# Attention P·V and softmax row sums rebuilt on 32-column TensorE tiles, with V stored without its ones columns and the reciprocal path double-buffered

A Trainium2 kernel in raw Bass for eight cores, reviewed for correctness before it was run.

## The reference

~~~python
import numpy as np
import jax
import jax.numpy as jnp
def _softmax(x, axis=-1):
    return jax.nn.softmax(x, axis=axis)
def _gelu(x):
    return jax.nn.gelu(x, approximate=True)
def _silu(x):
    return jax.nn.silu(x)
def _sigmoid(x):
    return jax.nn.sigmoid(x)
def _layernorm(x, axis=-1, eps=1e-5):
    m = jnp.mean(x, axis=axis, keepdims=True)
    v = jnp.var(x, axis=axis, keepdims=True)
    return (x - m) / jnp.sqrt(v + eps)
def _scatter_add(tgt, idx, src, axis=0):
    return tgt.at[idx].add(src)
def _segment_sum(src, seg, n):
    return jax.ops.segment_sum(src, seg, n)
kernel_name = 'mk_sandwich_d1_jaxref_1024_826f98'
def setup_inputs(seed: int = 0):
    np.random.seed(seed)
    _w = jnp.asarray
    def _L0_attn_setup():
        import math
        import jax, jax.numpy as jnp
        import numpy as np
        N_HEAD = 16
        STEP_DIM = 4
        def _make_mask(T):
            m = jnp.tril(jnp.ones((T, T), dtype=jnp.float32))
            cols = jnp.arange(T)
            keep_col = cols % STEP_DIM != STEP_DIM - 1
            return m * keep_col[None, :].astype(jnp.float32)
        key = jax.random.key(seed)
        ks = jax.random.split(key, 9)
        B, T, C = (2, 2048, 1024)
        s = 1.0 / math.sqrt(C)
        return {'x': jax.random.normal(ks[0], (B, T, C), dtype=jnp.float32), 'Wq': jax.random.normal(ks[1], (C, C), dtype=jnp.float32) * s, 'bq': jnp.zeros((C,), dtype=jnp.float32), 'Wk': jax.random.normal(ks[2], (C, C), dtype=jnp.float32) * s, 'bk': jnp.zeros((C,), dtype=jnp.float32), 'Wv': jax.random.normal(ks[3], (C, C), dtype=jnp.float32) * s, 'bv': jnp.zeros((C,), dtype=jnp.float32), 'Wp': jax.random.normal(ks[4], (C, C), dtype=jnp.float32) * s, 'bp': jnp.zeros((C,), dtype=jnp.float32)}
    _L0_attn_in = _L0_attn_setup()
    def _L0_ffn_setup():
        import jax, jax.numpy as jnp
        import numpy as np
        NUM_OPS, B, T, D = (8, 8, 512, 1024)
        key = jax.random.key(seed)
        k1, k2, k3, k4 = jax.random.split(key, 4)
        x = jax.random.normal(k1, (B, T, D), dtype=jnp.float32)
        W = jax.random.normal(k2, (NUM_OPS, D, D), dtype=jnp.float32) * 0.02
        b = jnp.zeros((NUM_OPS, D), dtype=jnp.float32)
        logits = 0.001 * jax.random.normal(k3, (NUM_OPS,), dtype=jnp.float32)
        u = jax.random.uniform(k4, (NUM_OPS,), dtype=jnp.float32, minval=1e-06, maxval=1.0 - 1e-06)
        return {'x': x, 'W': W, 'b': b, 'logits': logits, 'u': u}
    _L0_ffn_in = _L0_ffn_setup()
    _d = {
        "L0_attn_x": _L0_attn_in["x"],
        "L0_attn_Wq": _L0_attn_in["Wq"],
        "L0_attn_bq": _L0_attn_in["bq"],
        "L0_attn_Wk": _L0_attn_in["Wk"],
        "L0_attn_bk": _L0_attn_in["bk"],
        "L0_attn_Wv": _L0_attn_in["Wv"],
        "L0_attn_bv": _L0_attn_in["bv"],
        "L0_attn_Wp": _L0_attn_in["Wp"],
        "L0_attn_bp": _L0_attn_in["bp"],
        "L0_ffn_W": _L0_ffn_in["W"],
        "L0_ffn_b": _L0_ffn_in["b"],
        "L0_ffn_logits": _L0_ffn_in["logits"],
        "L0_ffn_u": _L0_ffn_in["u"],
    }
    _x0 = _d["L0_attn_x"]
    _d["L0_attn_x"] = jax.random.normal(jax.random.fold_in(jax.random.key(seed), 1), (4, 4096, 1024), dtype=_x0.dtype)
    del _x0
    return _d
def reference(L0_attn_x, L0_attn_Wq, L0_attn_bq, L0_attn_Wk, L0_attn_bk, L0_attn_Wv, L0_attn_bv, L0_attn_Wp, L0_attn_bp, L0_ffn_W, L0_ffn_b, L0_ffn_logits, L0_ffn_u):
    def _L0_attn_ref(x, Wq, bq, Wk, bk, Wv, bv, Wp, bp):
        import math
        import jax, jax.numpy as jnp
        import numpy as np
        N_HEAD = 16
        STEP_DIM = 4
        def _make_mask(T):
            m = jnp.tril(jnp.ones((T, T), dtype=jnp.float32))
            cols = jnp.arange(T)
            keep_col = cols % STEP_DIM != STEP_DIM - 1
            return m * keep_col[None, :].astype(jnp.float32)
        B, T, C = x.shape
        H = N_HEAD
        D = C // H
        def heads(y):
            return y.reshape(B, T, H, D).transpose(0, 2, 1, 3)
        q = heads(x @ Wq + bq)
        k = heads(x @ Wk + bk)
        v = heads(x @ Wv + bv)
        att = jnp.einsum('bhtd,bhsd->bhts', q, k) * (1.0 / math.sqrt(D))
        mask = _make_mask(T)
        att = jnp.where(mask[None, None, :, :] == 0, -jnp.inf, att)
        att = jax.nn.softmax(att, axis=-1)
        y = jnp.einsum('bhts,bhsd->bhtd', att, v)
        y = y.transpose(0, 2, 1, 3).reshape(B, T, C)
        return y @ Wp + bp
    def _L0_ffn_ref(x, W, b, logits, u):
        import jax, jax.numpy as jnp
        import numpy as np
        NUM_OPS, B, T, D = (8, 8, 512, 1024)
        gumbel = -jnp.log(-jnp.log(u))
        idx = jnp.argmax(jax.nn.log_softmax(logits) + gumbel)
        out = jnp.einsum('btd,de->bte', x, W[idx]) + b[idx]
        return out
    x = L0_attn_x
    x = x + _layernorm(_L0_attn_ref(_layernorm(x, axis=-1), L0_attn_Wq, L0_attn_bq, L0_attn_Wk, L0_attn_bk, L0_attn_Wv, L0_attn_bv, L0_attn_Wp, L0_attn_bp), axis=-1)
    x = x + _layernorm(_L0_ffn_ref(_layernorm(x, axis=-1), L0_ffn_W, L0_ffn_b, L0_ffn_logits, L0_ffn_u), axis=-1)
    return x
~~~

## The kernel before

This version passed the check below.

Parts that the change does not touch are left out, as marked.

~~~python
import numpy as np
import ml_dtypes
import concourse.bass as bass
import concourse.mybir as mybir
from concourse.bass_utils import run_bass_kernel_spmd
from concourse.bass_core_rust import IndirectOffsetOnAxis
F32 = mybir.dt.float32
BF16 = mybir.dt.bfloat16
I32 = mybir.dt.int32
AF = mybir.ActivationFunctionType
ALU = mybir.AluOpType
AX = mybir.AxisListType
B, T, C, H, D = 4, 4096, 1024, 16, 64
KT = 3072
TQ = 2048
NT = 4
EPS = 1e-5
SBUF_LOW = 2176
SBUF_HIGH = 229368
LOG8 = float(np.log(8.0))
BAND = 86
N0 = [0, 84, 170, 256, 340, 426]
DIAG = [[0], [1], [2, 5], [3, 4]]
# ... lines 24 to 41 left out
STEPS = []
FIRST, LAST = [], []
# ... lines 44 to 48 left out
NP = len(STEPS) // 2
BASE = [FIRST[8 * t] for t in range(NT)]
COUNT = [LAST[8 * t + 7] + 1 - FIRST[8 * t] for t in range(NT)]
# ... lines 52 to 74 left out
def post_units():
# ... lines 76 to 82 left out
    return mid, end
def spread(units, first, count):
    total = sum(unit_us(u) for u in units)
    out, done = {}, 0.0
# ... lines 87 to 122 left out
TILES = token_tiles()
Q_TILE = [6, 10, 20, 30]
KV_TILE = [0, 3, 14, 17, 24, 27, 34, 37]
def make_order():
# ... lines 127 to 166 left out
    for u, x in end.items():
# ... lines 168 to 185 left out
        elif u[0] == "O":
# ... lines 187 to 189 left out
            if u[2] == 1:
                z_free = x + 1.2 + 5.6 * late
                dve.append((x + 1.2, "zstat", u[1]))
                act.append((x + 1.2 + 4.0 * late, "zroot", u[1]))
                dve.append((x + 1.2 + 5.5 * late, "x1", u[1]))
                act.append((x + 1.2 + 10.0 * late, "x1root", u[1]))
                dve.append((x + 1.2 + 11.5 * late, "ln3", u[1]))
                sp.append((x + 1.2 + 12.5 * late, "turn", u[1]))
        elif u[0] == "F":
            late = 1.0 if x < start[4] else 0.4
            x = max(x, f_free)
            dve.append((x + 0.2, "fadd", u[1:]))
            if u[2] == 1:
                f_free = x + 1.2 + 6.1 * late
                dve.append((x + 1.2, "fstat", u[1]))
                act.append((x + 1.2 + 4.0 * late, "froot", u[1]))
                dve.append((x + 1.2 + 6.0 * late, "final", u[1]))
                sp.append((x + 1.2 + 9.0 * late, "store", u[1]))
                if u[1] + 4 < 16:
# ... lines 209 to 211 left out
    for i in range(40):
        x = ln[i]
        dve.append((x, "stats", i))
        if i < 10:
            act.append((x + 2.0, "rstd", i))
            dve.append((x + 3.3, "apply", i))
        else:
            act.append((x + 2.4, "rstd", i))
            dve.append((x + 4.3, "apply", i))
            sp.append((x + 5.3, "feature", i))
            if i + 3 < 40:
                sp.append((x + 5.4, "token", i + 3))
    sp.append((-400.0, "consts", 0))
    for i in range(10):
        sp.append((-399.0 + i, "token", i))
    sp.append((-393.5, "consts", 1))
    for i in range(3):
        sp.append((-250.0 + i, "token", 10 + i))
    dve.append((-400.0, "fixed", 0))
    act.append((-400.0, "warm", 0))
    act.append((ln[9] + 3.0, "gumbel", 0))
    dve.append((ln[9] + 12.0, "select", 0))
    dve.append((ln[39] + 4.4, "ones", 0))
    for m in range(NP):
        for a in range(2):
            x = begin[m] + 0.4 + 1.1 * a
            act.append((x, "exp", 2 * m + a))
            if masked(2 * m + a):
                pool.append((x + 1.1, "mask", 2 * m + a))
    for k in range(32):
        x = begin[LAST[k] + 2] if LAST[k] + 2 <= NP else begin[NP] + 1.0
        dve.append((x, "ycopy", k))
        sp.append((x + 1.4, "zrow", k))
        dve.append((x + 4.2, "zinv", k))
        sp.append((x + 4.6, "zout", k))
        sp.append((x + 7.6, "zback", k))
        dve.append((x + 13.5, "ynorm", k))
    pool.append((-400.0, "weights", 0))
    pool.append((end["Q", 3, 7] + 0.5, "wp", 0))
    pool.append((end["K", 7, 7] + 0.5, "wf", 0))
    pool.append((end["V", 7, 2, 1] + 0.5, "bf", 0))
    sp.append((end["V", 7, 2, 1] + 0.5, "biases", 0))
    return [sorted(q, key=lambda item: item[0]) for q in (pe, dve, act, pool, sp)]
PE_Q, DVE_Q, ACT_Q, POOL_Q, SP_Q = make_order()
def numbers(queue, *kinds):
    out = {}
    for _, kind, key in queue:
        if kind in kinds:
            out[key] = len(out) + 1
    return out
UNITS = [part[0] for _, kind, part in PE_Q if kind == "unit" and part[1] == 0]
UNIT_N = {u: i + 1 for i, u in enumerate(UNITS)}
EVD_N = numbers(DVE_Q, "evict")
EVA_N = numbers(ACT_Q, "evict")
SQ_N = numbers(DVE_Q, "square")
SQUARES = list(SQ_N)
NORM_N = numbers(DVE_Q, "norm")
MASK_N = numbers(POOL_Q, "mask")
ZADD_N = numbers(DVE_Q, "zadd")
FADD_N = numbers(DVE_Q, "fadd")
def build_nc():
    nc = bass.Bass("TRN2", target_bir_lowering=False, dynamic_dma_scratch_size=2048)
    xq_d = nc.dram_tensor("xq", [TQ, C], F32, kind="ExternalInput").ap()
    xkv_d = nc.dram_tensor("xkv", [KT, C], F32, kind="ExternalInput").ap()
    wq_d = nc.dram_tensor("wq", [C, C], F32, kind="ExternalInput").ap()
    wk_d = nc.dram_tensor("wk", [C, C], F32, kind="ExternalInput").ap()
    wv_d = nc.dram_tensor("wv", [C, C], F32, kind="ExternalInput").ap()
    wp_d = nc.dram_tensor("wp", [C, C], F32, kind="ExternalInput").ap()
    bq_d = nc.dram_tensor("bq", [128, 8], F32, kind="ExternalInput").ap()
    bk_d = nc.dram_tensor("bk", [128, 8], F32, kind="ExternalInput").ap()
    bv_d = nc.dram_tensor("bv", [1, C], F32, kind="ExternalInput").ap()
    bp_d = nc.dram_tensor("bp", [1, C], F32, kind="ExternalInput").ap()
    wf_d = nc.dram_tensor("wf", [8 * C, C], F32, kind="ExternalInput").ap()
    bf_d = nc.dram_tensor("bf", [8, C], F32, kind="ExternalInput").ap()
    lu_d = nc.dram_tensor("lu", [1, 16], F32, kind="ExternalInput").ap()
    mk_d = nc.dram_tensor("mk", [128, 6 * BAND], F32, kind="ExternalInput").ap()
    out_d = nc.dram_tensor("out", [TQ, C], F32, kind="ExternalOutput").ap()
    zscr_d = nc.dram_tensor("zscr", [32, C], F32, kind="Internal").ap()
    part = np.arange(128)
    sel_c = np.zeros((128, 32), dtype=ml_dtypes.bfloat16)
    sel_c[0:64, 0:16] = 1.0
    sel_c[64:128, 16:32] = 1.0
    cbf_c = nc.inline_tensor(
        np.concatenate([sel_c, np.full((128, 128), 1.0 / 16.0, dtype=ml_dtypes.bfloat16),
                        np.eye(128, dtype=ml_dtypes.bfloat16)], axis=1), name="c_bf").ap()
    cf = np.zeros((128, 24), dtype=np.float32)
    cf[:, 0:8] = 8 - np.arange(8)[None, :]
    cf[:, 8:16] = 128 * np.arange(8)[None, :] + part[:, None]
    for j in range(8):
        cf[:, 16 + j] = part // 32 == j % 4
    cf_c = nc.inline_tensor(cf, name="c_f").ap()
    place = {}
    top = [SBUF_LOW]
    def sb(name, shape, dt):
        size = int(np.prod(shape[1:])) * (2 if dt == BF16 else 4)
        place[name] = top[0]
        top[0] += (size + 31) // 32 * 32
        assert top[0] <= SBUF_HIGH
        return nc.alloc_sbuf_tensor_at(name, shape, dt, offset=place[name])
    def over(name, shape, dt, home, skip=0):
        return nc.alloc_sbuf_tensor_at(name, shape, dt, offset=place[home] + skip)
    Ksb = sb("Ksb", [128, 8, 8, 384], BF16)
    Vsb = sb("Vsb", [128, 24, 1040], BF16)
    QY = sb("QY", [128, NT, 8, 512], BF16)
    wkb = sb("wkb", [128, 8, C], BF16)
    wqb = sb("wqb", [128, 8, C], BF16)
    wvb = sb("wvb", [128, 8, C], BF16)
    Pr = sb("Pr", [128, 4, 2, 512], BF16)
    fmA = sb("fmA", [128, 8, 384], BF16)
    fmB = sb("fmB", [128, 8, 384], BF16)
    yev = [sb(f"yev{i}", [65, C], F32) for i in range(2)]
    zb = sb("zb", [64, C], F32)
    bvb = sb("bvb", [128, C], F32)
    ksq = sb("ksq", [128, 2048], BF16)
    mk = sb("mk_sb", [128, 6, BAND], BF16)
    ln3Tb = sb("ln3Tb", [128, 8, 128], BF16)
    cbf = sb("cbf", [128, 288], BF16)
    cfs = sb("cfs", [128, 24], F32)
    bqc = sb("bqc", [128, 8], F32)
    bkc = sb("bkc", [128, 8], F32)
    cst = sb("cst", [128, 2], F32)
    lnst = sb("lnst", [128, 2, 16], F32)
    zst = sb("zst", [128, 2, 16], F32)
    xst = sb("xst", [128, 2, 16], F32)
    fst = sb("fst", [128, 2, 16], F32)
    sml = sb("sml", [128, 4, 2], F32)
    nkm = sb("nkm", [128, 2, 8], F32)
    nqm = sb("nqm", [128, 2], F32)
    dgt = sb("dgt", [128, 4], F32)
    prodm = sb("prodm", [128, 8], BF16)
    cc = sb("cc", [128, 8], F32)
    negc = sb("negc", [128, 32], F32)
    zr = sb("zr", [128, 2, 8], F32)
    zi = sb("zi", [128, 2, 8], F32)
    lub = sb("lub", [128, 16], F32)
    gt = sb("gt", [128, 16], F32)
    gsc = sb("gsc", [128, 28], F32)
    gcol = sb("gcol", [128, 8], I32)
    gidx = sb("gidx", [128, 1], I32)
    xs_in = [over(f"xin{i}", [128, C], F32, "Vsb", 18 * 2080 + 4096 * i) for i in range(3)]
    fmQ = over("fmQ", [128, 8, 512], BF16, "Ksb", 6 * 6144)
    xs_lead = xs_in + [over(f"xq{i}", [128, C], F32, "QY", 8192 + 4096 * i) for i in range(6)] + [over("xz", [128, C], F32, "zb")]
    tok = [over(f"tok{i}", [128, C], BF16, "Ksb", 6 * 6144 + 8192 + 2048 * i) for i in range(2)]
    wpb = over("wpb", [128, 8, C], BF16, "wqb")
    wfb = over("wfb", [128, 8, C], BF16, "wkb")
    bpb = over("bpb", [128, C], F32, "wvb")
    bfb = over("bfb", [128, C], F32, "wvb", 4096)
    zf = over("zf", [128, C], F32, "wvb", 8192)
    ff = over("ff", [128, C], F32, "wvb", 12288)
    xr = [over(f"xr{i}", [128, C], F32, "fmA", 4096 * i) for i in range(3)] + [over("xr3", [128, C], F32, "ksq")]
    ln3 = over("ln3", [128, C], BF16, "bvb")
    ln3T = [over("ln3Ta", [128, 8, 128], BF16, "bvb", 2048), ln3Tb]
    fm = [fmA, fmB, fmQ]
    sps = [nc.alloc_psum_tensor(f"sps{i}", [128, 2, 512], F32) for i in range(2)]
    yab = nc.alloc_psum_tensor("yab", [128, 1024], F32)
    pj = [nc.alloc_psum_tensor(f"pj{i}", [128, 512], F32) for i in range(2)]
    def sem(name):
        return nc.alloc_semaphore(name=name)
    s_lead = [sem(f"s_lead{i}") for i in range(10)]
    s_tok = [sem(f"s_tok{i}") for i in range(3)]
    s_turnin = sem("s_turnin")
    s_feat = sem("s_feat")
    s_cbf = sem("s_cbf")
    s_const = sem("s_const")
# ... lines 376 to 382 left out
    s_fm = [sem(f"s_fm{i}") for i in range(2)]
    s_fixed = sem("s_fixed")
    s_gum = sem("s_gum")
    s_warm = sem("s_warm")
# ... lines 387 to 390 left out
    s_rstd = sem("s_rstd")
    s_apply = sem("s_apply")
    s_unit = sem("s_unit")
    s_evd = sem("s_evd")
    s_eva = sem("s_eva")
    s_sq = sem("s_sq")
    s_norm = sem("s_norm")
    s_bnd = sem("s_bnd")
    s_cmax = sem("s_cmax")
    s_clog = sem("s_clog")
    s_croot = sem("s_croot")
    s_negc = sem("s_negc")
    s_qk = sem("s_qk")
    s_exp = sem("s_exp")
    s_mask = sem("s_mask")
    s_pv = sem("s_pv")
    s_ycopy = sem("s_ycopy")
    s_zrow = [sem(f"s_zrow{i}") for i in range(2)]
    s_zinv = sem("s_zinv")
    s_zout = sem("s_zout")
    s_zback = sem("s_zback")
    s_ynorm = sem("s_ynorm")
    s_res = [sem(f"s_res{i}") for i in range(4)]
    s_zadd = sem("s_zadd")
    s_zbn = sem("s_zbn")
    s_zstat = sem("s_zstat")
    s_zlog = sem("s_zlog")
    s_zroot = sem("s_zroot")
    s_x1 = sem("s_x1")
    s_xbn = sem("s_xbn")
# ... lines 421 to 433 left out
    def evicted(u):
        if u[0] in "KQV":
            return (s_eva, EVA_N[u]) if u in EVA_N else (s_evd, EVD_N[u])
        if u[0] == "N":
            return s_norm, NORM_N[u]
# ... lines 439 to 444 left out
    def x_of(i):
        return xs_lead[i] if i < 10 else xs_in[i % 3]
    def turn_bank(i):
        return sps[i % 2][:, (i // 2) % 2, :].bitcast(BF16).rearrange("p (c f) -> p c f", c=8)
    def tensor_engine():
        PE = nc.tensor
        def wait_tiles(first, count):
            if first < 10:
                PE.wait_ge(s_feat, first + count)
            else:
                for i in (first + count - 2, first + count - 1):
                    PE.wait_ge(s_fm[i % 2], 16 * (i // 2 - 4))
        def turnin(i):
            PE.wait_ge(s_apply, i + 1)
            if i >= 4:
                PE.wait_ge(s_feat, i - 3)
            for c in range(8):
                mm = PE.transpose(turn_bank(i)[:, c, :], tok[i % 2][:, 128 * c:128 * c + 128], cbf[:, 160:288])
            mm.then_inc(s_turnin, 1)
        def unit(part):
            u, c0, c1 = part
# ... lines 466 to 470 left out
            if u[0] == "K":
                _, g, e = u
                if e == 0 and c0 == 0:
                    wait_tiles(KV_TILE[g], 3)
                if g == 0 and e % 4 == 0:
                    PE.wait_ge(s_w["wk", e // 4], 16)
                for c in range(c0, c1):
                    mm = PE.matmul(ps[:, 0:384], wkb[:, c, 128 * e:128 * e + 128], fm[g % 2][:, c, :],
                                   start=(c == 0), stop=(c == 7))
            elif u[0] == "Q":
                _, t, e = u
                if e == 0 and c0 == 0:
                    wait_tiles(Q_TILE[t], 4)
                for c in range(c0, c1):
                    if t == 0 and e == 0 and c % 4 == 0:
                        PE.wait_ge(s_w["wq", c // 4], 16)
                    mm = PE.matmul(ps[:], wqb[:, c, 128 * e:128 * e + 128], fmQ[:, c, :],
                                   start=(c == 0), stop=(c == 7))
            elif u[0] == "V":
                _, g, sc, eh = u
                for c in range(c0, c1):
                    if (g, sc, eh) == (0, 0, 0) and c % 4 == 0:
                        PE.wait_ge(s_w["wv", c // 4], 16)
                    mm = PE.matmul(ps[:], fm[g % 2][:, c, 128 * sc:128 * sc + 128],
                                   wvb[:, c, 512 * eh:512 * eh + 512], start=(c == 0), stop=(c == 7))
            elif u[0] == "N":
                w = 384 if u[1] == "K" else 512
                PE.wait_ge(s_sq, SQ_N[u])
                for j in range(4):
                    mm = PE.matmul(ps[32 * j:32 * j + 32, 0:w], cbf[:, 0:32], ksq[:, w * j:w * j + w],
                                   start=True, stop=True, tile_position=(0, 32 * j))
            elif u[0] == "C":
                PE.wait_ge(s_bnd, 4 * (u[1] + 1))
                mm = PE.matmul(ps[:, 0:8], cbf[:, 32:160], prodm[:], start=True, stop=True)
            elif u[0] == "O":
                _, s, eh = u
                t, j = s // 4, s % 4
                if j == 0 and eh == 0 and c0 == 0:
                    PE.wait_ge(s_ynorm, 16 * (t + 1))
                for c in range(c0, c1):
                    if s == 0 and eh == 0 and c % 4 == 0:
                        PE.wait_ge(s_w["wp", c // 4], 16)
                    mm = PE.matmul(ps[:], QY[:, t, c, 128 * j:128 * j + 128],
                                   wpb[:, c, 512 * eh:512 * eh + 512], start=(c == 0), stop=(c == 7))
            else:
                _, s, eh = u
                if eh == 0 and c0 == 0:
                    PE.wait_ge(s_turn[s % 2], 16 * (s // 2 + 1))
                for c in range(c0, c1):
                    if s == 0 and eh == 0:
                        PE.wait_ge(s_wf[c], 16)
                    mm = PE.matmul(ps[:], ln3T[s % 2][:, c, :],
                                   wfb[:, c, 512 * eh:512 * eh + 512], start=(c == 0), stop=(c == 7))
            if c1 == whole(u)[2]:
                mm.then_inc(s_unit, 1)
        def qk(m):
            for s in (2 * m, 2 * m + 1):
                k, parts = STEPS[s]
                t, hp = k // 8, k % 8
                if s == 2 * FIRST[8 * t]:
                    qk_ready(t)
                if s >= 2:
                    PE.wait_ge(s_exp, s - 1)
                for c, n0, w, off in parts:
                    g, kc = c // 3, 128 * (c % 3)
                    PE.matmul(sps[s % 2][:, 0, off:off + w], Ksb[0:64, g, hp, kc:kc + 128],
                              QY[0:64, t, hp, n0:n0 + w], start=True, stop=True, tile_position=(0, 0))
                    mm = PE.matmul(sps[s % 2][:, 1, off:off + w], Ksb[64:128, g, hp, kc:kc + 128],
                                   QY[64:128, t, hp, n0:n0 + w], start=True, stop=True, tile_position=(64, 0))
                mm.then_inc(s_qk, 1)
        def qk_ready(t):
            for u in (("K", 2 * t, 7), ("K", 2 * t + 1, 7), ("Q", t, 7)):
                ev_sem, ev_n = evicted(u)
                PE.wait_ge(ev_sem, ev_n)
        def pv(m):
            k, _ = STEPS[2 * m]
            t, hp = k // 8, k % 8
            if m == FIRST[k]:
                if hp == 0:
                    PE.wait_ge(s_evd, EVD_N["V", 2 * t + 1, 2, 1])
                if t == 3 and hp == 0:
                    PE.wait_ge(s_fixed, 4)
                if k > 0:
                    PE.wait_ge(s_ycopy, k)
            for s in (2 * m, 2 * m + 1):
                if masked(s):
                    PE.wait_ge(s_mask, MASK_N[s])
                else:
                    PE.wait_ge(s_exp, s + 1)
                _, parts = STEPS[s]
                for c, n0, w, off in parts:
                    first = s == 2 * FIRST[k]
                    final = s == 2 * LAST[k] + 1 and off + w == 428
                    for hd in range(2):
                        h = 2 * hp + hd
                        mm = PE.matmul(yab[0:65, 512 * hd + n0:512 * hd + n0 + w],
                                       Vsb[:, c, 65 * h:65 * h + 65], Pr[:, s % 4, hd, off:off + w],
                                       start=first, stop=final)
            mm.then_inc(s_pv, 1)
        PE.wait_ge(s_cbf, 16)
        for _, kind, key in PE_Q:
            if kind == "unit":
                unit(key)
            elif kind == "turnin":
                turnin(key)
            elif kind == "qk":
                qk(key)
            else:
                pv(key)
    def vector_engine():
        V = nc.vector
        def stats(i):
            x, st = x_of(i), lnst[:, i % 2, :]
            if i < 10:
                V.wait_ge(s_lead[i], 16)
            else:
                V.wait_ge(s_tok[i % 3], 16 * ((i - 10) // 3 + 1))
            V.bn_stats(out=st[:, 0:6], in_=x[:, 0:512]).then_inc(s_bn, 1)
            V.bn_stats(out=st[:, 6:12], in_=x[:, 512:1024]).then_inc(s_bn, 1)
            V.wait_ge(s_bn, 2 * i + 2)
            V.bn_aggr(out=st[:, 12:14], in_=st[:, 0:12]).then_inc(s_stat, 1)
        def apply(i):
# ... lines 593 to 598 left out
            V.tensor_scalar(out=tok[i % 2][:], in0=x_of(i)[:], scalar1=st[:, 12:13], scalar2=st[:, 15:16],
                            op0=ALU.subtract, op1=ALU.mult).then_inc(s_apply, 1)
        def evict(u):
            ps = pj[UNIT_N[u] % 2]
            V.wait_ge(s_unit, UNIT_N[u])
            if u[0] == "V":
                _, g, sc, eh = u
                if u == ("V", 0, 0, 0):
                    V.wait_ge(s_bv, 16)
                dst = Vsb[:, 3 * g + sc, :].rearrange("p (h c) -> p h c", c=65)[:, 8 * eh:8 * eh + 8, 0:64]
                V.tensor_tensor(out=dst, in0=ps[:].rearrange("p (h c) -> p h c", c=64),
                                in1=bvb[:, 512 * eh:512 * eh + 512].rearrange("p (h c) -> p h c", c=64),
                                op=ALU.add).then_inc(s_evd, 1)
            elif u[0] == "K":
                _, g, e = u
                V.tensor_scalar(out=Ksb[:, g, e, :], in0=ps[:, 0:384], scalar1=bkc[:, e:e + 1], scalar2=None,
                                op0=ALU.add).then_inc(s_evd, 1)
            else:
                _, t, e = u
                V.tensor_scalar(out=QY[:, t, e, :], in0=ps[:], scalar1=bqc[:, e:e + 1], scalar2=None,
                                op0=ALU.add).then_inc(s_evd, 1)
        def square(u):
            _, what, n, half = u
            ev_sem, ev_n = evicted((what, n, 4 * half + 3))
            V.wait_ge(ev_sem, ev_n)
            if SQ_N[u] > 1:
                V.wait_ge(s_unit, UNIT_N[SQUARES[SQ_N[u] - 2]])
            if what == "K":
                src = Ksb[:, n, 4 * half:4 * half + 4, :].rearrange("p e f -> p (e f)")
                V.tensor_tensor(out=ksq[:, 0:1536], in0=src, in1=src, op=ALU.mult).then_inc(s_sq, 1)
            else:
                src = QY[:, n, 4 * half:4 * half + 4, :].rearrange("p e f -> p (e f)")
                V.tensor_tensor(out=ksq[:], in0=src, in1=src, op=ALU.mult).then_inc(s_sq, 1)
        def norm(u):
            _, what, n, half = u
            ps = pj[UNIT_N[u] % 2]
            V.wait_ge(s_unit, UNIT_N[u])
            if what == "K":
                V.reduce_max(out=nkm[:, half, n:n + 1], in_=ps[:, 0:384], axis=AX.X).then_inc(s_norm, 1)
            else:
                V.reduce_max(out=nqm[:, half:half + 1], in_=ps[:], axis=AX.X).then_inc(s_norm, 1)
        def bound(n):
            V.wait_ge(s_norm, max(NORM_N["N", "K", 2 * n + 1, 1], NORM_N["N", "Q", n, 1]))
            V.reduce_max(out=dgt[:, 0:2], in_=nkm[:, :, 0:2 * n + 2], axis=AX.X).then_inc(s_bnd, 1)
            V.wait_ge(s_bnd, 4 * n + 1)
            V.tensor_tensor(out=dgt[:, 2:4], in0=dgt[:, 0:2], in1=nqm[:], op=ALU.mult).then_inc(s_bnd, 1)
            V.wait_ge(s_bnd, 4 * n + 2)
            for h in range(2):
                V.tensor_scalar(out=prodm[:, 4 * h:4 * h + 4], in0=cfs[:, 16 + 4 * h:20 + 4 * h],
                                scalar1=dgt[:, 2 + h:3 + h], scalar2=None, op0=ALU.mult).then_inc(s_bnd, 1)
        def cmax(n):
            V.wait_ge(s_unit, UNIT_N["C", n])
            V.tensor_scalar(out=cc[:], in0=pj[UNIT_N["C", n] % 2][:, 0:8], scalar1=1e-12, scalar2=None,
                            op0=ALU.max).then_inc(s_cmax, 1)
        def negate(n):
            V.wait_ge(s_croot, n + 1)
            V.tensor_scalar(out=negc[:, 8 * n:8 * n + 8], in0=cc[:], scalar1=0.5, scalar2=-1.0,
                            op0=ALU.add, op1=ALU.mult).then_inc(s_negc, 1)
        def select():
            V.wait_ge(s_gum, 2)
            V.tensor_tensor(out=gsc[:, 0:8], in0=lub[:, 0:8], in1=gt[:, 8:16], op=ALU.subtract).then_inc(s_sel, 1)
            V.wait_ge(s_sel, 1)
            V.reduce_max(out=gsc[:, 8:9], in_=gsc[:, 0:8], axis=AX.X).then_inc(s_sel, 1)
            V.wait_ge(s_sel, 2)
            V.tensor_scalar(out=gsc[:, 9:17], in0=gsc[:, 0:8], scalar1=gsc[:, 8:9], scalar2=None,
                            op0=ALU.is_ge).then_inc(s_sel, 1)
            V.wait_ge(s_sel, 3)
            V.tensor_tensor(out=gsc[:, 0:8], in0=gsc[:, 9:17], in1=cfs[:, 0:8], op=ALU.mult).then_inc(s_sel, 1)
            V.wait_ge(s_sel, 4)
            V.reduce_max(out=gsc[:, 17:18], in_=gsc[:, 0:8], axis=AX.X).then_inc(s_sel, 1)
            V.wait_ge(s_sel, 5)
            V.tensor_scalar(out=gsc[:, 18:19], in0=gsc[:, 17:18], scalar1=-1024.0, scalar2=8192.0,
                            op0=ALU.mult, op1=ALU.add).then_inc(s_sel, 1)
            V.tensor_scalar(out=gidx[:], in0=gsc[:, 17:18], scalar1=-1.0, scalar2=8.0,
                            op0=ALU.mult, op1=ALU.add).then_inc(s_sel, 1)
            V.wait_ge(s_sel, 6)
            V.tensor_scalar(out=gcol[:], in0=cfs[:, 8:16], scalar1=gsc[:, 18:19], scalar2=None,
                            op0=ALU.add).then_inc(s_sel, 1)
        def ycopy(k):
            V.wait_ge(s_pv, LAST[k] + 1)
            if k >= 2:
                V.wait_ge(s_ynorm, 2 * k - 2)
            V.tensor_copy(out=yev[k % 2][:], in_=yab[0:65, :]).then_inc(s_ycopy, 1)
        def zinv(k):
            V.wait_ge(s_zrow[k % 2], 16 * (k // 2 + 1))
            V.reciprocal(out=zi[:, k % 2, :], in_=zr[:, k % 2, :]).then_inc(s_zinv, 1)
        def ynorm(k):
            t, hp = k // 8, k % 8
            V.wait_ge(s_zback, 16 * (k + 1))
            V.tensor_tensor(out=QY[0:64, t, hp, :], in0=yev[k % 2][0:64, 0:512], in1=zb[:, 0:512],
                            op=ALU.mult).then_inc(s_ynorm, 1)
            V.tensor_tensor(out=QY[64:128, t, hp, :], in0=yev[k % 2][0:64, 512:1024], in1=zb[:, 512:1024],
                            op=ALU.mult).then_inc(s_ynorm, 1)
        def zadd(key):
            s, eh = key
            u = ("O", s, eh)
            if u == ("O", 0, 0):
                V.wait_ge(s_bp, 16)
            V.wait_ge(s_unit, UNIT_N[u])
            if s > 0:
                V.wait_ge(s_x1, 2 * s - 1)
                V.wait_ge(s_zbn, 2 * s - 1 + eh)
            V.tensor_tensor(out=zf[:, 512 * eh:512 * eh + 512], in0=pj[UNIT_N[u] % 2][:],
                            in1=bpb[:, 512 * eh:512 * eh + 512], op=ALU.add).then_inc(s_zadd, 1)
        def zstat(s):
            st = zst[:, s % 2, :]
# ... lines 705 to 709 left out
        def x1(s):
# ... lines 711 to 713 left out
            V.scalar_tensor_tensor(out=xr[s % 4][:], in0=zf[:], scalar=st[:, 15:16], in1=xr[s % 4][:],
                                   op0=ALU.mult, op1=ALU.add).then_inc(s_x1, 1)
            V.tensor_tensor(out=sml[:, s % 4, 0:1], in0=st[:, 12:13], in1=st[:, 15:16], op=ALU.mult).then_inc(s_x1, 1)
            V.wait_ge(s_x1, 2 * s + 1)
            for eh in range(2):
# ... lines 719 to 721 left out
        def layer3(s):
# ... lines 723 to 726 left out
            V.tensor_scalar(out=ln3[:], in0=xr[s % 4][:], scalar1=xt[:, 12:13], scalar2=xt[:, 15:16],
                            op0=ALU.subtract, op1=ALU.mult).then_inc(s_ln3, 1)
        def fadd(key):
            s, eh = key
# ... lines 731 to 736 left out
            V.tensor_tensor(out=ff[:, 512 * eh:512 * eh + 512], in0=pj[UNIT_N[u] % 2][:],
                            in1=bfb[:, 512 * eh:512 * eh + 512], op=ALU.add).then_inc(s_fadd, 1)
        def fstat(s):
            st = fst[:, s % 2, :]
# ... lines 741 to 744 left out
            V.bn_aggr(out=st[:, 12:14], in_=st[:, 0:12]).then_inc(s_fstat, 1)
        def final(s):
            st, x = fst[:, s % 2, :], xr[s % 4]
            V.wait_ge(s_froot, s + 1)
            V.scalar_tensor_tensor(out=x[:], in0=ff[:], scalar=st[:, 15:16], in1=x[:],
                                   op0=ALU.mult, op1=ALU.add).then_inc(s_fin, 1)
            V.scalar_tensor_tensor(out=sml[:, s % 4, 1:2], in0=st[:, 12:13], scalar=st[:, 15:16],
                                   in1=sml[:, s % 4, 0:1], op0=ALU.mult, op1=ALU.add).then_inc(s_fin, 1)
            V.wait_ge(s_fin, 2 * s + 2)
            V.tensor_scalar(out=x[:], in0=x[:], scalar1=sml[:, s % 4, 1:2], scalar2=None,
                            op0=ALU.subtract).then_inc(s_done, 1)
        for _, kind, key in DVE_Q:
            if kind == "fixed":
                V.memset(cst[:, 0:1], EPS).then_inc(s_fixed, 1)
                V.memset(cst[:, 1:2], -LOG8).then_inc(s_fixed, 1)
                V.memset(Vsb[:, 0:18, :].rearrange("p t (h c) -> p (t h) c", c=65)[:, :, 64:65],
                         1.0).then_inc(s_fixed, 1)
            elif kind == "ones":
                V.wait_ge(s_apply, 40)
                V.memset(Vsb[:, 18:24, :].rearrange("p t (h c) -> p (t h) c", c=65)[:, :, 64:65],
                         1.0).then_inc(s_fixed, 1)
            elif kind == "select":
                V.wait_ge(s_const, 48)
                select()
            elif kind == "stats":
                stats(key)
            elif kind == "apply":
                apply(key)
            elif kind == "evict":
                evict(key)
# ... lines 775 to 802 left out
            else:
                final(key)
    def scalar_engine():
        A = nc.scalar
# ... lines 807 to 865 left out
        for _, kind, key in ACT_Q:
            if kind == "warm":
                A.wait_ge(s_fixed, 2)
                A.activation(out=gt[:, 0:1], in_=cst[:, 0:1], func=AF.Ln).then_inc(s_warm, 1)
            elif kind == "feature":
# ... lines 871 to 891 left out
    def pool_engine():
        G = nc.gpsimd
        def load(name, dst, src, h):
            G.dma_start(out=dst[:, :, 512 * h:512 * h + 512],
                        in_=src[:, 512 * h:512 * h + 512].rearrange("(c p) f -> p c f", p=128)
                        ).then_inc(s_w[name, h], 16)
        def mask(s):
# ... lines 899 to 905 left out
            op.then_inc(s_mask, 1)
        def load_rows(name, dst, src, h):
            G.dma_start(out=dst[:, 4 * h:4 * h + 4, :],
                        in_=src[512 * h:512 * h + 512, :].rearrange("(c p) f -> p c f", p=128)
# ... lines 910 to 939 left out
    def sync_engine():
        S = nc.sync
        def token(i):
# ... lines 943 to 950 left out
            else:
                if i == 10:
                    S.wait_ge(s_w["wq", 1], 16)
                S.wait_ge(s_apply, i - 2 if i >= 13 else i % 3 + 1)
                S.dma_start(out=x_of(i)[:], in_=src[row:row + 128, :]).then_inc(s_tok[i % 3], 16)
        def feature(i):
            what, row, slot, _ = TILES[i]
            S.wait_ge(s_apply, i + 1)
            if what == "q" and row >= 512:
                S.wait_ge(s_unit, UNIT_N["Q", row // 512 - 1, 7])
            if what == "kv" and row >= 768:
                S.wait_ge(s_unit, UNIT_N["V", row // 384 - 2, 2, 1])
            S.dma_start(out=fm_view(i), in_=tok[i % 2][:], transpose=True).then_inc(s_fm[i % 2], 16)
        for _, kind, key in SP_Q:
            if kind == "token":
                token(key)
            elif kind == "consts" and key == 0:
                S.dma_start(out=cbf[:], in_=cbf_c).then_inc(s_cbf, 16)
            elif kind == "consts":
                S.dma_start(out=lub[:], in_=lu_d[0].partition_broadcast(128)).then_inc(s_lu, 16)
                S.dma_start(out=cfs[:], in_=cf_c).then_inc(s_const, 16)
                S.dma_start(out=bqc[:], in_=bq_d).then_inc(s_const, 16)
                S.dma_start(out=bkc[:], in_=bk_d).then_inc(s_const, 16)
                S.dma_start(out=bvb[:], in_=bv_d[0].partition_broadcast(128)).then_inc(s_bv, 16)
            elif kind == "feature":
                feature(key)
            elif kind == "zrow":
                S.wait_ge(s_ycopy, key + 1)
                S.dma_start(out=zr[:, key % 2, :], in_=yev[key % 2][64:65, :]).then_inc(s_zrow[key % 2], 16)
            elif kind == "zout":
                S.wait_ge(s_zinv, key + 1)
                S.dma_start(out=zscr_d[key].rearrange("(p f) -> p f", p=128),
                            in_=zi[:, key % 2, :]).then_inc(s_zout, 16)
            elif kind == "zback":
                S.wait_ge(s_zout, 16 * (key + 1))
                if key > 0:
                    S.wait_ge(s_ynorm, 2 * key)
                S.dma_start(out=zb[:], in_=zscr_d[key].partition_broadcast(64)).then_inc(s_zback, 16)
            elif kind == "biases":
                S.wait_ge(s_unit, UNIT_N["V", 7, 2, 1])
                S.dma_start(out=bpb[:], in_=bp_d[0].partition_broadcast(128)).then_inc(s_bp, 16)
            elif kind == "resid":
                if key == 0:
                    S.wait_ge(s_unit, UNIT_N["V", 7, 2, 1])
                if key >= 4:
                    S.wait_ge(s_out[key % 4], 16 * (key // 4))
                S.dma_start(out=xr[key % 4][:], in_=xq_d[128 * key:128 * key + 128, :]).then_inc(s_res[key % 4], 16)
            elif kind == "turn":
                S.wait_ge(s_ln3, key + 1)
                if key >= 2:
                    S.wait_ge(s_unit, UNIT_N["F", key - 2, 1])
                S.dma_start(out=ln3T[key % 2][:], in_=ln3[:], transpose=True).then_inc(s_turn[key % 2], 16)
            else:
                S.wait_ge(s_done, key + 1)
# ... lines 1005 to 1013 left out
_NC_CACHE = {}
# ... lines 1015 to 1018 left out
def kernel(L0_attn_x, L0_attn_Wq, L0_attn_bq, L0_attn_Wk, L0_attn_bk,
           L0_attn_Wv, L0_attn_bv, L0_attn_Wp, L0_attn_bp,
           L0_ffn_W, L0_ffn_b, L0_ffn_logits, L0_ffn_u):
    x = np.ascontiguousarray(np.asarray(L0_attn_x, dtype=np.float32))
    wq = np.ascontiguousarray(np.asarray(L0_attn_Wq, dtype=np.float32))
    wk = np.ascontiguousarray(np.asarray(L0_attn_Wk, dtype=np.float32))
    wv = np.ascontiguousarray(np.asarray(L0_attn_Wv, dtype=np.float32))
    wp = np.ascontiguousarray(np.asarray(L0_attn_Wp, dtype=np.float32))
    bq = np.asarray(L0_attn_bq, dtype=np.float32)
    bk = np.asarray(L0_attn_bk, dtype=np.float32)
    bv = np.asarray(L0_attn_bv, dtype=np.float32)
# ... lines 1030 to 1059 left out
~~~

## The change

The change replaces the 65-wide P·V matmul, whose last column held ones, with four 32-column tiles per step that fill all 128 partitions of one PSUM bank. Row sums move to separate 32-column matmuls against a constant block of ones; even and odd steps accumulate in different quadrants of a second bank and are added afterwards. V becomes a dense `[128, 24, 1024]` array, so the ones memsets go away. Both heads are then normalised by one full-width multiply, with `zb` and its semaphores double-buffered by head pair.

~~~diff
--- before.py
+++ after.py
@@ -230,9 +230,8 @@
     dve.append((-400.0, "fixed", 0))
     act.append((-400.0, "warm", 0))
     act.append((ln[9] + 3.0, "gumbel", 0))
     dve.append((ln[9] + 12.0, "select", 0))
-    dve.append((ln[39] + 4.4, "ones", 0))
     for m in range(NP):
         for a in range(2):
             x = begin[m] + 0.4 + 1.1 * a
             act.append((x, "exp", 2 * m + a))
@@ -292,9 +291,10 @@
     sel_c[0:64, 0:16] = 1.0
     sel_c[64:128, 16:32] = 1.0
     cbf_c = nc.inline_tensor(
         np.concatenate([sel_c, np.full((128, 128), 1.0 / 16.0, dtype=ml_dtypes.bfloat16),
-                        np.eye(128, dtype=ml_dtypes.bfloat16)], axis=1), name="c_bf").ap()
+                        np.eye(128, dtype=ml_dtypes.bfloat16), np.ones((128, 32), dtype=ml_dtypes.bfloat16),
+                        np.zeros((128, 32), dtype=ml_dtypes.bfloat16)], axis=1), name="c_bf").ap()
     cf = np.zeros((128, 24), dtype=np.float32)
     cf[:, 0:8] = 8 - np.arange(8)[None, :]
     cf[:, 8:16] = 128 * np.arange(8)[None, :] + part[:, None]
     for j in range(8):
@@ -310,23 +310,24 @@
         return nc.alloc_sbuf_tensor_at(name, shape, dt, offset=place[name])
     def over(name, shape, dt, home, skip=0):
         return nc.alloc_sbuf_tensor_at(name, shape, dt, offset=place[home] + skip)
     Ksb = sb("Ksb", [128, 8, 8, 384], BF16)
-    Vsb = sb("Vsb", [128, 24, 1040], BF16)
+    Vsb = sb("Vsb", [128, 24, C], BF16)
     QY = sb("QY", [128, NT, 8, 512], BF16)
     wkb = sb("wkb", [128, 8, C], BF16)
     wqb = sb("wqb", [128, 8, C], BF16)
     wvb = sb("wvb", [128, 8, C], BF16)
     Pr = sb("Pr", [128, 4, 2, 512], BF16)
     fmA = sb("fmA", [128, 8, 384], BF16)
     fmB = sb("fmB", [128, 8, 384], BF16)
-    yev = [sb(f"yev{i}", [65, C], F32) for i in range(2)]
-    zb = sb("zb", [64, C], F32)
+    yev = sb("yev", [128, 2, 512], F32)
+    zev = sb("zev", [128, 2, 512], F32)
+    zb = sb("zb", [128, 2, 512], F32)
     bvb = sb("bvb", [128, C], F32)
     ksq = sb("ksq", [128, 2048], BF16)
     mk = sb("mk_sb", [128, 6, BAND], BF16)
     ln3Tb = sb("ln3Tb", [128, 8, 128], BF16)
-    cbf = sb("cbf", [128, 288], BF16)
+    cbf = sb("cbf", [128, 352], BF16)
     cfs = sb("cfs", [128, 24], F32)
     bqc = sb("bqc", [128, 8], F32)
     bkc = sb("bkc", [128, 8], F32)
     cst = sb("cst", [128, 2], F32)
@@ -340,16 +341,16 @@
     dgt = sb("dgt", [128, 4], F32)
     prodm = sb("prodm", [128, 8], BF16)
     cc = sb("cc", [128, 8], F32)
     negc = sb("negc", [128, 32], F32)
-    zr = sb("zr", [128, 2, 8], F32)
-    zi = sb("zi", [128, 2, 8], F32)
+    zr = sb("zr", [64, 2, 2, 16], F32)
+    zi = sb("zi", [64, 2, 2, 16], F32)
     lub = sb("lub", [128, 16], F32)
     gt = sb("gt", [128, 16], F32)
     gsc = sb("gsc", [128, 28], F32)
     gcol = sb("gcol", [128, 8], I32)
     gidx = sb("gidx", [128, 1], I32)
-    xs_in = [over(f"xin{i}", [128, C], F32, "Vsb", 18 * 2080 + 4096 * i) for i in range(3)]
+    xs_in = [over(f"xin{i}", [128, C], F32, "Vsb", 18 * 2048 + 4096 * i) for i in range(3)]
     fmQ = over("fmQ", [128, 8, 512], BF16, "Ksb", 6 * 6144)
     xs_lead = xs_in + [over(f"xq{i}", [128, C], F32, "QY", 8192 + 4096 * i) for i in range(6)] + [over("xz", [128, C], F32, "zb")]
     tok = [over(f"tok{i}", [128, C], BF16, "Ksb", 6 * 6144 + 8192 + 2048 * i) for i in range(2)]
     wpb = over("wpb", [128, 8, C], BF16, "wqb")
@@ -362,9 +363,10 @@
     ln3 = over("ln3", [128, C], BF16, "bvb")
     ln3T = [over("ln3Ta", [128, 8, 128], BF16, "bvb", 2048), ln3Tb]
     fm = [fmA, fmB, fmQ]
     sps = [nc.alloc_psum_tensor(f"sps{i}", [128, 2, 512], F32) for i in range(2)]
-    yab = nc.alloc_psum_tensor("yab", [128, 1024], F32)
+    yps = nc.alloc_psum_tensor("yps", [128, 512], F32)
+    zps = nc.alloc_psum_tensor("zps", [128, 512], F32)
     pj = [nc.alloc_psum_tensor(f"pj{i}", [128, 512], F32) for i in range(2)]
     def sem(name):
         return nc.alloc_semaphore(name=name)
     s_lead = [sem(f"s_lead{i}") for i in range(10)]
@@ -404,12 +406,14 @@
     s_exp = sem("s_exp")
     s_mask = sem("s_mask")
     s_pv = sem("s_pv")
     s_ycopy = sem("s_ycopy")
+    s_zcopy = sem("s_zcopy")
+    s_zsum = sem("s_zsum")
     s_zrow = [sem(f"s_zrow{i}") for i in range(2)]
     s_zinv = sem("s_zinv")
     s_zout = sem("s_zout")
-    s_zback = sem("s_zback")
+    s_zback = [sem(f"s_zback{i}") for i in range(2)]
     s_ynorm = sem("s_ynorm")
     s_res = [sem(f"s_res{i}") for i in range(4)]
     s_zadd = sem("s_zadd")
     s_zbn = sem("s_zbn")
@@ -505,9 +509,9 @@
             elif u[0] == "O":
                 _, s, eh = u
                 t, j = s // 4, s % 4
                 if j == 0 and eh == 0 and c0 == 0:
-                    PE.wait_ge(s_ynorm, 16 * (t + 1))
+                    PE.wait_ge(s_ynorm, 8 * (t + 1))
                 for c in range(c0, c1):
                     if s == 0 and eh == 0 and c % 4 == 0:
                         PE.wait_ge(s_w["wp", c // 4], 16)
                     mm = PE.matmul(ps[:], QY[:, t, c, 128 * j:128 * j + 128],
@@ -547,10 +551,8 @@
             t, hp = k // 8, k % 8
             if m == FIRST[k]:
                 if hp == 0:
                     PE.wait_ge(s_evd, EVD_N["V", 2 * t + 1, 2, 1])
-                if t == 3 and hp == 0:
-                    PE.wait_ge(s_fixed, 4)
                 if k > 0:
                     PE.wait_ge(s_ycopy, k)
             for s in (2 * m, 2 * m + 1):
                 if masked(s):
@@ -562,11 +564,28 @@
                     first = s == 2 * FIRST[k]
                     final = s == 2 * LAST[k] + 1 and off + w == 428
                     for hd in range(2):
                         h = 2 * hp + hd
-                        mm = PE.matmul(yab[0:65, 512 * hd + n0:512 * hd + n0 + w],
-                                       Vsb[:, c, 65 * h:65 * h + 65], Pr[:, s % 4, hd, off:off + w],
-                                       start=first, stop=final)
+                        for half in range(2):
+                            j = 64 * hd + 32 * half
+                            PE.matmul(yps[j:j + 32, n0:n0 + w], Vsb[:, c, 64 * h + 32 * half:64 * h + 32 * half + 32],
+                                      Pr[:, s % 4, hd, off:off + w], start=first, stop=final, tile_position=(0, j))
+        def rowsum(m):
+            k, _ = STEPS[2 * m]
+            first, final = m == FIRST[k], m == LAST[k]
+            if first and k > 0:
+                PE.wait_ge(s_zcopy, k)
+            if first and k < 8:
+                for hd in range(2):
+                    PE.matmul(zps[64 + 32 * hd:96 + 32 * hd, :], cbf[:, 320:352], Pr[:, 2 * m % 4, hd, :],
+                              start=True, stop=False, tile_position=(0, 64 + 32 * hd))
+            for i in range(len(STEPS[2 * m][1])):
+                for a in range(2):
+                    _, n0, w, off = STEPS[2 * m + a][1][i]
+                    for hd in range(2):
+                        j = 32 * (2 * a + hd)
+                        mm = PE.matmul(zps[j:j + 32, n0:n0 + w], cbf[:, 288:320], Pr[:, (2 * m + a) % 4, hd, off:off + w],
+                                       start=first and not (a == 1 and k < 8), stop=final and off > 0, tile_position=(0, j))
             mm.then_inc(s_pv, 1)
         PE.wait_ge(s_cbf, 16)
         for _, kind, key in PE_Q:
             if kind == "unit":
@@ -576,8 +595,9 @@
             elif kind == "qk":
                 qk(key)
             else:
                 pv(key)
+                rowsum(key)
     def vector_engine():
         V = nc.vector
         def stats(i):
             x, st = x_of(i), lnst[:, i % 2, :]
@@ -604,12 +624,10 @@
             if u[0] == "V":
                 _, g, sc, eh = u
                 if u == ("V", 0, 0, 0):
                     V.wait_ge(s_bv, 16)
-                dst = Vsb[:, 3 * g + sc, :].rearrange("p (h c) -> p h c", c=65)[:, 8 * eh:8 * eh + 8, 0:64]
-                V.tensor_tensor(out=dst, in0=ps[:].rearrange("p (h c) -> p h c", c=64),
-                                in1=bvb[:, 512 * eh:512 * eh + 512].rearrange("p (h c) -> p h c", c=64),
-                                op=ALU.add).then_inc(s_evd, 1)
+                V.tensor_tensor(out=Vsb[:, 3 * g + sc, 512 * eh:512 * eh + 512], in0=ps[:],
+                                in1=bvb[:, 512 * eh:512 * eh + 512], op=ALU.add).then_inc(s_evd, 1)
             elif u[0] == "K":
                 _, g, e = u
                 V.tensor_scalar(out=Ksb[:, g, e, :], in0=ps[:, 0:384], scalar1=bkc[:, e:e + 1], scalar2=None,
                                 op0=ALU.add).then_inc(s_evd, 1)
@@ -676,19 +694,21 @@
                             op0=ALU.add).then_inc(s_sel, 1)
         def ycopy(k):
             V.wait_ge(s_pv, LAST[k] + 1)
             if k >= 2:
-                V.wait_ge(s_ynorm, 2 * k - 2)
-            V.tensor_copy(out=yev[k % 2][:], in_=yab[0:65, :]).then_inc(s_ycopy, 1)
+                V.wait_ge(s_ynorm, k - 1)
+            V.tensor_copy(out=yev[:, k % 2, :], in_=yps[:]).then_inc(s_ycopy, 1)
+            V.tensor_copy(out=zev[:, k % 2, :], in_=zps[:]).then_inc(s_zcopy, 1)
         def zinv(k):
-            V.wait_ge(s_zrow[k % 2], 16 * (k // 2 + 1))
-            V.reciprocal(out=zi[:, k % 2, :], in_=zr[:, k % 2, :]).then_inc(s_zinv, 1)
+            V.wait_ge(s_zrow[k % 2], 32 * (k // 2 + 1))
+            V.tensor_tensor(out=zi[:, k % 2, 0, :], in0=zr[:, k % 2, 0, :], in1=zr[:, k % 2, 1, :],
+                            op=ALU.add).then_inc(s_zsum, 1)
+            V.wait_ge(s_zsum, k + 1)
+            V.reciprocal(out=zi[:, k % 2, 1, :], in_=zi[:, k % 2, 0, :]).then_inc(s_zinv, 1)
         def ynorm(k):
             t, hp = k // 8, k % 8
-            V.wait_ge(s_zback, 16 * (k + 1))
-            V.tensor_tensor(out=QY[0:64, t, hp, :], in0=yev[k % 2][0:64, 0:512], in1=zb[:, 0:512],
-                            op=ALU.mult).then_inc(s_ynorm, 1)
-            V.tensor_tensor(out=QY[64:128, t, hp, :], in0=yev[k % 2][0:64, 512:1024], in1=zb[:, 512:1024],
+            V.wait_ge(s_zback[k % 2], 32 * (k // 2 + 1))
+            V.tensor_tensor(out=QY[:, t, hp, :], in0=yev[:, k % 2, :], in1=zb[:, k % 2, :],
                             op=ALU.mult).then_inc(s_ynorm, 1)
         def zadd(key):
             s, eh = key
             u = ("O", s, eh)
@@ -756,14 +776,8 @@
         for _, kind, key in DVE_Q:
             if kind == "fixed":
                 V.memset(cst[:, 0:1], EPS).then_inc(s_fixed, 1)
                 V.memset(cst[:, 1:2], -LOG8).then_inc(s_fixed, 1)
-                V.memset(Vsb[:, 0:18, :].rearrange("p t (h c) -> p (t h) c", c=65)[:, :, 64:65],
-                         1.0).then_inc(s_fixed, 1)
-            elif kind == "ones":
-                V.wait_ge(s_apply, 40)
-                V.memset(Vsb[:, 18:24, :].rearrange("p t (h c) -> p (t h) c", c=65)[:, :, 64:65],
-                         1.0).then_inc(s_fixed, 1)
             elif kind == "select":
                 V.wait_ge(s_const, 48)
                 select()
             elif kind == "stats":
@@ -974,19 +988,24 @@
                 S.dma_start(out=bvb[:], in_=bv_d[0].partition_broadcast(128)).then_inc(s_bv, 16)
             elif kind == "feature":
                 feature(key)
             elif kind == "zrow":
-                S.wait_ge(s_ycopy, key + 1)
-                S.dma_start(out=zr[:, key % 2, :], in_=yev[key % 2][64:65, :]).then_inc(s_zrow[key % 2], 16)
+                S.wait_ge(s_zcopy, key + 1)
+                for a in range(2):
+                    S.dma_start(out=zr[:, key % 2, a, :], in_=zev[64 * a:64 * a + 64:32, key % 2, :]
+                                ).then_inc(s_zrow[key % 2], 16)
             elif kind == "zout":
                 S.wait_ge(s_zinv, key + 1)
-                S.dma_start(out=zscr_d[key].rearrange("(p f) -> p f", p=128),
-                            in_=zi[:, key % 2, :]).then_inc(s_zout, 16)
+                S.dma_start(out=zscr_d[key].rearrange("(p f) -> p f", p=64),
+                            in_=zi[:, key % 2, 1, :]).then_inc(s_zout, 16)
             elif kind == "zback":
                 S.wait_ge(s_zout, 16 * (key + 1))
-                if key > 0:
-                    S.wait_ge(s_ynorm, 2 * key)
-                S.dma_start(out=zb[:], in_=zscr_d[key].partition_broadcast(64)).then_inc(s_zback, 16)
+                if key > 1:
+                    S.wait_ge(s_ynorm, key - 1)
+                for hd in range(2):
+                    S.dma_start(out=zb[64 * hd:64 * hd + 64, key % 2, :],
+                                in_=zscr_d[key, 512 * hd:512 * hd + 512].partition_broadcast(64)
+                                ).then_inc(s_zback[key % 2], 16)
             elif kind == "biases":
                 S.wait_ge(s_unit, UNIT_N["V", 7, 2, 1])
                 S.dma_start(out=bpb[:], in_=bp_d[0].partition_broadcast(128)).then_inc(s_bp, 16)
             elif kind == "resid":
~~~

## The check

The check is the build for the chip, then a run in the instruction-level simulator with its race detector on. The run must end, and the outputs must be finite and agree with the reference within bounds. The ways it can end:

A. it passes
B. a data race: two accesses to the same memory (SBUF, PSUM or DRAM) that nothing orders, a PSUM bank conflict among them
C. a semaphore race: a wait that different increments can meet, or an increment or clear that is not ordered with a wait and can change what the wait sees
D. deadlock or hang: instructions wait on each other for ever, whether the build finds the cycle, the simulator stops, or the run times out
E. NaN or inf turns up in an output or on the way
F. wrong values: finite, but they differ from the reference by more than the check allows
G. a read of memory that was never written or still holds another tile's data, or an access out of bounds
H. the build refuses the kernel: no space, an operand or instruction that the hardware rules do not allow, or a check of the builder such as low-precision accumulation
I. the chip stops the program with an error

## The review, before the run

**PSUM accumulation (highest risk).** A `start` clears written-bits per bank and quadrant, as the Trainium skill's PSUM page states. In `yps` each quadrant `j = 64*hd + 32*half` gets one `start`, in step `2*FIRST[k]`. That step must be a single 512-wide part, because the old code already depended on it.

In `zps`, quadrants 0 and 1 belong to a=0, and quadrants 2 and 3 to a=1.
- For t=0, the second step should be the 428-wide chunk 1, which leaves columns 0:84 uncovered. The zero matmul with `start=True` first writes all 512 columns of quadrants 2 and 3, and the a=1 matmul then omits `start`. It reads `Pr[:, 2*m % 4, hd, :]`, a full-width step already waited for in `pv`, so 0 × finite = 0.
- For t>0, both first steps should be full chunks with `start=True`.
- `range(len(STEPS[2*m][1]))` needs equal part counts within a pair. With 6t full steps and then DIAG, the pairs are (full, full), ([0],[1]) and ([2,5],[3,4]), so the counts match. The generator is not shown, but `off + w == 428` on the last step fits this order.

**Banks.** `sps` takes 4, `yps` 1, `zps` 1 and `pj` 2, which makes 8. `pv` waits `s_ycopy` ≥ k and `rowsum` waits `s_zcopy` ≥ k before reusing their banks. `s_pv` now increments on the last row-sum matmul, after every read of `Pr` in the pair, so both the reuse of `Pr` and the DVE copies are covered.

**Tile positions.** K=128, M=32 at `(0, j)` is the form the passing "N" unit already uses.

**Counts.**
- `ynorm` increments once per k. `ycopy(k)` waits k-1, which is `ynorm(k-2)`. "O" waits `8*(t+1)`.
- `zrow` issues two DMAs, 32 per k, on a parity semaphore; `zinv` waits `32*(k//2+1)`. `zback` works the same way.
- A new round on either semaphore starts only after `ynorm(k-2)`, so no wait is ambiguous.
- `s_fixed` now reaches 2. The visible waiters need 2, and the wait for 4 was removed.

**Buffer reuse.**
- `zev`, `zr` and `zi` of k-2 are closed by the chain `ycopy(k)` ← `ynorm(k-2)` ← `zback(k-2)` ← `zout(k-2)` ← `zinv(k-2)` ← `zrow(k-2)`.
- `zback(k)` waits `s_ynorm` ≥ k-1 before overwriting its half of `zb`. The early `xz` alias was finished long before.
- The sum-to-reciprocal dependency waits `s_zsum` ≥ k+1.

**Removed "ones" entry.** It held a DVE wait on `s_apply` ≥ 40 before writes into the region shared with `xs_in`. The new offsets fit exactly: 18·2048 + 3·4096 = 49152 = 24·2048. Chunks 18–19 lie on xin0, 20–21 on xin1 and 22–23 on xin2, which adds no overlap to the old layout. A V(6) evict after `apply(39)` is a write after a read on one engine, in unchanged queue order, and still needs a wait that covers `apply(39)`, directly or through another engine, or an explicit drain. If K(7) precedes V(6) on PE, `wait_tiles` orders it through `s_fm` and `feature(39)`. That unit order is not shown.

**Layouts.** `zps` rows 0/32 and 64/96 are hd 0/1 for a=0 and a=1. `zr` partition p holds flat indices 16p..16p+15 of hd·512+n. `zscr` keeps that order, and `zb[64*hd:...]` matches `yps`. V columns 64h+32·half match QY partition 64·hd+d.

**Space.** Vsb −768, cbf +128, zr and zi +384 bytes, so the total shrinks. The new cbf width is 32+128+128+32+32 = 352.

**Numerics.** Row sums stay fp32, with one extra add. All of `zps` is written before it is copied.

**Least trusted place.** The source `zev[64*a:64*a+64:32, key % 2, :]` steps 32 partitions, and its shape [2,512] feeds a [64,16] destination. The old DMA already paired [1,1024] with [128,8], so equal shapes are not required. The partition step sits in dim 0, the only dim where the DMA page permits one. What remains is whether the builder accepts the stride and leaves the destination's partition dim unsplit.

Chances: A 79%, B 6%, C 2%, D 2%, E 1%, F 4%, G 2%, H 4%, I 0%.
Forecast: A.

## The result

The version passed the check. It also gave the right result on a Trainium2 chip.

## Why

The version passed and was right on the chip. No run with a part left out is shown, so every slip below is reasoned from the code and not run.

**The `zps` starts.** Odd steps sum into the quadrants at partitions 64 and 96. In the first pair of t=0, the odd step appears to be `DIAG` chunk 1, with `N0` = 84 and width 428, so it never touches columns 0:84. The code first runs a matmul of `cbf[:, 320:352]` (zeros) against `Pr[:, 2*m % 4, hd, :]`, 512 wide, with `start=True`. The a=1 matmul then accumulates, because `start=first and not (a == 1 and k < 8)` is false there. Without the zero matmul, columns 0:84 of those quadrants would hold whatever was there before, and `zinv` adds them to the true sum. The zero product needs finite `Pr`; step 2m is full width and `pv` has already waited for it. For k ≥ 8 the first pair should be two 512-wide steps, so both may start.

**Four starts in one bank.** `yps` gets one `start` in each of four quadrants, at `j = 64 * hd + 32 * half`. The Trainium skill's "PSUM — Partial Sum Buffer" page says `first_mm` clears bits over the bank times the quadrants written, so the starts do not disturb each other.

**When the sums are read.** `mm.then_inc(s_pv, 1)` now hangs on the last matmul of `rowsum`, and `ycopy` copies both banks after `V.wait_ge(s_pv, LAST[k] + 1)`. Left at the end of `pv`, the increment would have let `zps` be copied while its last sums were still being written. In the other direction, `pv` waits `s_ycopy` ≥ k for `yps`, and `rowsum` waits `s_zcopy` ≥ k for `zps`.

**Counts.** `ynorm` now increments once per k, 32 in all. Every waiter shown changed with it: `ycopy` waits k − 1, "O" waits `8 * (t + 1)`, and `zback` waits key − 1. Had "O" kept `16 * (t + 1)`, the wait of t=2 would already have asked for 48 of the 32 increments and could not be met. `zrow` and `zback` each issue two DMAs on a parity semaphore, 32 per k, and the waits are `32 * (k // 2 + 1)`. A wait for 16 could be met by increments of both transfers before either was whole.

**Slots.** `ycopy(k)` waits for `ynorm(k-2)`. In turn, that one waited for `zback(k-2)`, `zout(k-2)`, `zinv(k-2)` and `zrow(k-2)`. So `yev`, `zev`, `zr` and `zi` of that parity are free, and no increment of a later round on `s_zrow` or `s_zback` can meet an earlier wait. `zback(k)` waits for `ynorm(k-2)` before it overwrites its half of `zb`. Inside `zinv`, `V.wait_ge(s_zsum, k + 1)` orders the reciprocal behind the add on the same engine.

**The overlay on V.** `xs_in` starts at 18·2048 and ends at 24·2048. The old pitch of 2080 made chunks 19 and 21 straddle two input buffers. The new pitch puts each chunk inside one, so no overlap is new.

**Layout.** Source rows 64a and 64a + 32 are heads 0 and 1. Flat index 512·hd + n goes to `zr` partition by 16s, to `zscr` in the same order, and back as 512 columns per head into `zb[64 * hd:64 * hd + 64, ...]`. That matches rows 64·hd + d of `yps` and `QY`.

**Not settled.** The lines that build `STEPS` and those that order `exp` and `mask` against `Pr` are left out. The pairing above is inferred from `DIAG` and `off + w == 428`. The pass fits it but does not prove it separately.

## On a chip

A simulator pass leaves open the PSUM state a chip inherits: the PSUM page says data and written-bits persist from the previous kernel, and that `first_mm` works per bank and quadrant. The code opens each quadrant of `yps` and `zps` with `start=True`, and the chip run gave the right result; how many runs or which earlier kernels that covers is not shown.

## The review in hindsight

The forecast was right. The deciding step was the trace of `zps`: "leaves columns 0:84 uncovered. The zero matmul with `start=True` first writes all 512 columns of quadrants 2 and 3". It worked from the widths that `N0` and `DIAG` imply instead of trusting the odd-looking condition on `k < 8`.

The recount of `s_ynorm` at all its changed waiters, and the chain from `ycopy(k)` back to `zrow(k-2)`, closed the race and hang suspicions over those counts and buffers. The place it trusted least, the source `zev[64*a:64*a+64:32, key % 2, :]` with a partition step of 32, was accepted by the build and gave right values in both runs. It also marked the hidden step generator and unit order as not shown instead of assuming them silently.

## What to carry to other kernels

When an accumulation is split over several quadrants of a PSUM bank, find the first write of each quadrant and check that it starts the group and covers every column read later; if a partial part comes first, something must write the rest. When an instruction's increments per trip change, list every waiter on that semaphore and recount, including those on other engines. When two DMAs share a semaphore, wait for the full total of both, as the DMA page says an intermediate value does not tell which bytes have landed, and check that no later DMA on that semaphore can be issued before both have landed.
